# A change to a kernel

A Trainium2 kernel in Tile for eight cores. Each change is traced through the code before it is run; then its result is given, and at the end why.

## The inputs

From the reference program:

~~~python
kernel_name = 'mk_decoder_postln_d1_seqx_r8_bb0b5a'
~~~

The reference program's inputs, by name, type and shape, before any split over the cores:

~~~text
x: bfloat16 [16, 128, 128]
ctx_1024: bfloat16 [16, 128, 128]
L0_attn_Wq: bfloat16 [128, 128]
L0_attn_bq: bfloat16 [128]
L0_attn_Wk: bfloat16 [128, 128]
L0_attn_bk: bfloat16 [128]
L0_attn_Wv: bfloat16 [128, 128]
L0_attn_bv: bfloat16 [128]
L0_attn_Wo: bfloat16 [128, 128]
L0_attn_bo: bfloat16 [128]
L0_attn_Weq: bfloat16 [128, 128]
L0_attn_beq: bfloat16 [128]
L0_attn_Wek: bfloat16 [128, 128]
L0_attn_bek: bfloat16 [128]
L0_attn_amp_w: bfloat16 [16, 128]
L0_attn_amp_b: bfloat16 [16]
L0_attn_ph_w: bfloat16 [16, 128]
L0_attn_ph_b: bfloat16 [16]
L0_attn_mix_w: bfloat16 [16, 8, 8]
L0_attn_mix_b: bfloat16 [16, 8]
L0_attn_ln_g: bfloat16 [128]
L0_attn_ln_b: bfloat16 [128]
L0_xattn_Wq: bfloat16 [128, 128]
L0_xattn_bq: bfloat16 [128]
L0_xattn_Wk: bfloat16 [128, 128]
L0_xattn_bk: bfloat16 [128]
L0_xattn_Wv: bfloat16 [128, 128]
L0_xattn_bv: bfloat16 [128]
L0_xattn_Wo: bfloat16 [128, 128]
L0_xattn_bo: bfloat16 [128]
L0_ffn_gate_w: bfloat16 [16, 128]
L0_ffn_w1: bfloat16 [16, 128, 64]
L0_ffn_w3: bfloat16 [16, 128, 64]
L0_ffn_w2: bfloat16 [16, 64, 128]
~~~

## The kernel

This version passes the check below.

~~~python
from contextlib import ExitStack
import ml_dtypes
import numpy as np
from concourse import mybir
from concourse.libnrt import PhysicalAddress, get_dma_mask_from_physical, logical_to_physical_core_id
BF = mybir.dt.bfloat16
FH = mybir.dt.float16
F32 = mybir.dt.float32
I32 = mybir.dt.int32
ALU = mybir.AluOpType
AF = mybir.ActivationFunctionType
ET = mybir.EngineType
P = 128
H = 16
HD = 8
ISC = float(1.0 / np.sqrt(8.0))
RHI = 1e25
RT = float(np.sqrt(128.0))
R130 = float(np.sqrt(128.0 / 130.0))
def input_shard_spec():
    s = (("core_a", "core_b", "hbm"), None, None)
    return {"x": s, "ctx_1024": s}
def _tables():
    p = np.arange(P)
    mask4 = ((p[:, None] % 32) // 8 == np.arange(4)[None, :]).astype(np.float32)
    blk = ((p[:, None] // 8) == np.arange(H)[None, :]).astype(np.float32)
    sel = np.zeros((P, 8, P), np.float32)
    for a in range(8):
        for q in range(P):
            sel[2 * a + q // 64, a, q] = 1.0
    pos = 2 * (p % 64) + p // 64
    dec = 0.5 * np.exp(-0.1 * np.abs(pos[:, None] - pos[None, :]).astype(np.float32))
    bf = ml_dtypes.bfloat16
    return np.concatenate([mask4, blk], axis=1).astype(bf), sel.reshape(P, 1024).astype(bf), dec.astype(np.float32)
def _eps_cols():
    e = np.sqrt(64e-5)
    a = np.float16(e)
    return float(a), float(np.float16(e - float(a)))
def kernel(tc, ins, outs):
    nc = tc.nc
    out = outs[0]
    V, S, G, T = nc.vector, nc.scalar, nc.gpsimd, nc.tensor
    tb_np, sel_np, dec_np = _tables()
    tb_d = nc.inline_tensor(tb_np, name="c_tb")
    sel_d = nc.inline_tensor(sel_np, name="c_sel")
    dec_d = nc.inline_tensor(dec_np, name="c_dec")
    with (
        tc.sbuf_pool(name="const", bufs=1) as cp,
        tc.sbuf_pool(name="work", bufs=1) as wp,
        tc.sbuf_pool(name="exps", bufs=8) as ep,
        tc.psum_pool(name="sc", bufs=4) as scp,
        tc.psum_pool(name="mm", bufs=4) as mp,
        tc.manual_schedule(),
        ExitStack() as stack,
    ):
        def row(ap):
            return ap.rearrange("(o p) -> o p", o=1)
        def col(ap):
            return ap.rearrange("(p o) -> p o", o=1)
        A = lambda k: ins["L0_attn_" + k]
        X = lambda k: ins["L0_xattn_" + k]
        def load(eng, name, shape, src, dt=BF):
            t = cp.tile(shape, dt, name=name)
            eng.dma_start(out=t[:], in_=src)
            return t
        S.preload_act_table_set("silu_and_others")
        br = cp.tile([P, 160], BF, name="br")
        V.memset(br[:], 0.0)
        ones = cp.tile([P, 256], BF, name="ones")
        V.memset(ones[:], 1.0)
        apb = br[:, 0:32]
        xvrow = br[:, 32:160]
        sp, gp = nc.sync, nc.gpsimd
        x_sb = load(sp, "x_sb", [P, 2, P], ins["x"][:, :, :].rearrange("b t d -> t b d"))
        ident = cp.tile([P, P], BF, name="ident")
        G.memset(ident[:], 1.0)
        G.affine_select(out=ident[:], in_=ident[:], pattern=[[-1, P]], compare_op=ALU.is_equal, fill=0.0, base=0, channel_multiplier=1)
        Weq = load(gp, "Weq", [P, P], A("Weq")[:, :])
        tb = load(gp, "tb", [P, 20], tb_d[:, :])
        Wek = load(sp, "Wek", [P, P], A("Wek")[:, :])
        beq = load(gp, "beq", [P, 1], col(A("beq")[:]))
        bek = load(gp, "bek", [P, 1], col(A("bek")[:]))
        Wk = load(sp, "Wk", [P, P], A("Wk")[:, :])
        Wq = load(sp, "Wq", [P, P], A("Wq")[:, :])
        apw = cp.tile([32, P], BF, name="apw")
        sp.dma_start(out=apw[0:16, :], in_=A("amp_w")[:, :])
        sp.dma_start(out=apw[16:32, :], in_=A("ph_w")[:, :])
        gp.dma_start(out=apb[0:1, 0:16], in_=row(A("amp_b")[:]))
        gp.dma_start(out=apb[0:1, 16:32], in_=row(A("ph_b")[:]))
        bqc = load(gp, "bqc", [P, 1], col(A("bq")[:]))
        mixn = load(sp, "mixn", [P, HD], A("mix_w").rearrange("h o d -> (h o) d"))
        dec = load(sp, "dec", [P, P], dec_d[:, :], F32)
        Wv = load(sp, "Wv", [P, P], A("Wv")[:, :])
        rv = cp.tile([P, 256], BF, name="rv")
        bd = cp.tile([P, H, HD], BF, name="bd")
        G.tensor_tensor(bd[:], mixn[:].unsqueeze(1).to_broadcast([P, H, HD]), tb[:, 4:20].unsqueeze(2).to_broadcast([P, H, HD]), ALU.mult)
        G.tensor_copy(rv[:, 0:P], ident[:])
        bvc = load(gp, "bvc", [P, 1], col(A("bv")[:]))
        mbc = load(gp, "mbc", [P, 1], A("mix_b")[:, :].rearrange("h (d o) -> (h d) o", o=1))
        Wo = load(sp, "Wo", [P, P], A("Wo")[:, :])
        c_sb = load(sp, "c_sb", [P, 2, P], ins["ctx_1024"][:, :, :].rearrange("b t d -> t b d"))
        xWk = load(sp, "xWk", [P, P], X("Wk")[:, :])
        xWv = load(sp, "xWv", [P, P], X("Wv")[:, :])
        lnb = load(sp, "lnb", [P, P], row(A("ln_b")[:]).to_broadcast([P, P]))
        lng = load(sp, "lng", [P, P], row(A("ln_g")[:]).to_broadcast([P, P]))
        xWq = load(sp, "xWq", [P, P], X("Wq")[:, :])
        xWo = load(sp, "xWo", [P, P], X("Wo")[:, :])
        gw = load(sp, "gw", [16, P], ins["L0_ffn_gate_w"][:, :])
        boc = load(sp, "boc", [P, 1], col(A("bo")[:]))
        xbqc = load(sp, "xbqc", [P, 1], col(X("bq")[:]))
        sp.dma_start(out=xvrow[0:1, :], in_=row(X("bv")[:]))
        xboc = load(sp, "xboc", [P, 1], col(X("bo")[:]))
        w2 = load(sp, "w2", [P, 8, P], ins["L0_ffn_w2"][:, :, :].rearrange("(a e) i o -> (e i) a o", e=2))
        sel = load(sp, "sel", [P, 8, P], sel_d[:, :].rearrange("e (a q) -> e a q", a=8))
        w1 = load(sp, "w1", [P, 16, 64], ins["L0_ffn_w1"][:, :, :].rearrange("e h i -> h e i"))
        w3 = load(sp, "w3", [P, 16, 64], ins["L0_ffn_w3"][:, :, :].rearrange("e h i -> h e i"))
        pid = cp.tile([P, P], BF, name="pid")
        V.tensor_copy(pid[:].rearrange("p (s t) -> p s t", s=2), ident[:].rearrange("p (t s) -> p s t", s=2))
        nhz = cp.tile([P, 2], F32, name="nhz")
        V.memset(nhz[:, 0:1], -0.5)
        V.memset(nhz[:, 1:2], 0.0)
        nhalf = nhz[:, 0:1]
        vaug = wp.tile([P, 2, H, 9], FH, name="vaug")
        V.memset(vaug[:, :, :, 8:9], 1.0)
        v2aug = wp.tile([P, 2, H, 9], FH, name="v2aug")
        V.memset(v2aug[:, :, :, 8:9], 1.0)
        ea, eb = _eps_cols()
        epsc = cp.tile([P, 2], FH, name="epsc")
        V.memset(epsc[:], 0.0)
        for r, e in ((0, ea), (32, eb)):
            V.memset(epsc[r : r + 1, 0:1], e)
            V.memset(epsc[r : r + 1, 1:2], -e)
        em = [wp.tile([P, P], BF, name=f"em{b}") for b in range(2)]
        for b in range(2):
            V.memset(em[b][:], 0.0)
        every = wp.tile([64, 2, 8, 256], BF, name="every")
        FILL = {"s0": 2, "s1": 8, "x10": 15, "x11": 1, "c0": 2, "c1": 2, "x20": 2, "x21": 4, "ctx1": 6, "gpt1": 6, "q20": 4, "q21": 3}
        def warm(ap, n):
            for _ in range(n):
                T.matmul(ap, lhsT=ones[:, 0:P], rhs=ones[:, 0:P], start=True, stop=True, skip_group_check=True)
        def warmt(ap, n):
            idn = identh if ap.dtype == FH else ident
            for _ in range(n):
                T.transpose(ap, idn[:], idn[:])
        def tps(srcs, name="ps_t", dt=BF, idn=None):
            ps = mp.tile([P, len(srcs), P], dt, name=name, tag="mm")
            for i, s in enumerate(srcs):
                T.transpose(ps[:, i, : s.shape[0]], s, ident[: s.shape[0], : s.shape[0]])
            return ps
        def flat(t):
            return t.rearrange("p a b -> p (a b)")
        identh = cp.tile([P, P], FH, name="identh")
        V.tensor_copy(identh[:], ident[:])
        cen = cp.tile([P, P], BF, name="cen")
        V.tensor_scalar(cen[:], ident[:], -1.0 / P, None, ALU.add)
        cenh = cp.tile([P, P], FH, name="cenh")
        V.tensor_scalar(cenh[:], ident[:], -1.0 / P, None, ALU.add)
        xT = cp.tile([P, 2, P], BF, name="xT")
        xTf = flat(xT[:])
        psx = mp.tile([P, 2, P], F32, name="psx", tag="mm")
        warm(psx[:, 0, :], 16)
        for b in range(2):
            T.matmul(psx[:, b, :], lhsT=x_sb[:, b, :], rhs=pid[:], start=True, stop=True)
        V.tensor_copy(xT[:], psx[:])
        wA = cp.tile([P, 2, P], BF, name="wA")
        peq = scp.tile([P, 256], F32, name="peq", tag="sc")
        pek = scp.tile([P, 256], F32, name="pek", tag="sc")
        ps = mp.tile([P, 2, P], BF, name="ps_t", tag="mm")
        T.transpose(ps[:, 0, :], Wek[:], ident[:])
        warm(peq[:, 0:P], 3)
        T.transpose(ps[:, 1, :], Weq[:], ident[:])
        S.copy(wA[:], ps[:])
        maskrep = cp.tile([P, 4, P], FH, name="maskrep")
        V.tensor_copy(maskrep[:], tb[:, 0:4].unsqueeze(2).to_broadcast([P, 4, P]))
        warm(peq[:, 0:P], 5)
        for i, t in ((1, peq), (0, pek)):
            T.matmul(t[:], lhsT=wA[:, i, :], rhs=xTf, start=True, stop=True, skip_group_check=True)
        ekT = wp.tile([P, 256], FH, name="ekT")
        eqT = wp.tile([P, 256], FH, name="eqT")
        qT = wp.tile([P, 256], FH, name="qT")
        kT = wp.tile([P, 256], FH, name="kT")
        eqm = [wp.tile([P, 4, P], FH, name=f"eqm{b}") for b in range(2)]
        qm = [wp.tile([P, 4, P], FH, name=f"qm{b}") for b in range(2)]
        q2m = [wp.tile([P, 4, P], FH, name=f"q2m{b}") for b in range(2)]
        def masked(eng, dst, src):
            eng.tensor_tensor(dst[:], src.unsqueeze(1).to_broadcast([P, 4, P]), maskrep[:], ALU.mult)
        S.activation(eqT[:], peq[:], AF.Identity, bias=beq[:])
        wA2 = cp.tile([P, 2, P], BF, name="wA2")
        ps = tps([Wk[:], Wq[:]])
        S.activation(ekT[:], pek[:], AF.Identity, bias=bek[:])
        S.copy(wA2[:], ps[:])
        masked(V, eqm[0], eqT[:, 0:P])
        ps = tps([apw[:]])
        apT = cp.tile([P, 32], BF, name="apT")
        S.copy(apT[:], ps[:, 0, 0:32])
        pk_ = mp.tile([P, 256], F32, name="pk_", tag="mm")
        pq_ = mp.tile([P, 256], F32, name="pq_", tag="mm")
        mmp = [mp, "mm"]
        sct = {}
        ctxt = {}
        def hslice(j):
            return slice(32 * j, 32 * j + 32)
        def E(b, j):
            sc = scp.tile([P, 4, P], F32, name="sc", tag="sc")
            sct[b, j] = sc
            T.matmul(sc[:], lhsT=ekT[hslice(j), b * P : b * P + P], rhs=eqm[b][hslice(j)], start=True, stop=False, skip_group_check=True)
        def M(b, j):
            sc = sct[b, j]
            V.tensor_tensor(sc[:], sc[:], dec[:].unsqueeze(1).to_broadcast([P, 4, P]), ALU.mult)
        exs = {}
        def SM(b, j):
            sc = sct[b, j]
            T.matmul(sc[:], lhsT=kT[hslice(j), b * P : b * P + P], rhs=qm[b][hslice(j)], start=False, stop=True, skip_group_check=True)
        def EX(b, j):
            ex = ep.tile([P, 4, P], BF, name="ex")
            exs[b, j] = ex
            S.activation(ex[:], sct[b, j][:], AF.Exp, scale=ISC)
        def AVn(b):
            ctxt[b] = mmp[0].tile([P, H, 9], F32, name="ctx", tag=mmp[1])
        def AV(b, j, va):
            for h in range(4):
                T.matmul(ctxt[b][:, 4 * j + h, :], lhsT=exs[b, j][:, h, :], rhs=va[:, b, 4 * j + h, :], start=True, stop=True)
        def CS(b, js=range(4)):
            for j in js:
                sc = scp.tile([P, 4, P], F32, name="sc", tag="sc")
                T.matmul(sc[:], lhsT=k2T[hslice(j), b * P : b * P + P], rhs=q2m[b][hslice(j)], start=True, stop=True, skip_group_check=True)
                sct[b, j] = sc
        def CX(b, j):
            ex = ep.tile([P, 4, P], BF, name="ex")
            exs[b, j] = ex
            S.activation(ex[:], sct[b, j][:], AF.Exp, scale=ISC)
        rall = wp.tile([P, 4, H], F32, name="rall")
        t12 = wp.tile([P, 2, 2, H, HD], F32, name="t12")
        D = {}
        def n1(b, slot, name):
            ctx = ctxt[b]
            r = rall[:, slot, :]
            V.reciprocal(r, ctx[:, :, 8:9].rearrange("p h o -> p (h o)"))
            cn = wp.tile([P, H, HD], FH, name="cn_" + name)
            V.tensor_tensor(cn[:], ctx[:, :, 0:8], r.unsqueeze(2).to_broadcast([P, H, HD]), ALU.mult)
            D["cn", name] = cn
        def nT(name):
            pt = mmp[0].tile([P, P], FH, name="pt", tag=mmp[1])
            if mmp[1] == "mm":
                warmt(pt[:], FILL.get(name, 0))
            T.transpose(pt[:], D["cn", name][:].rearrange("p h d -> p (h d)"), identh[:])
            D["pt", name] = pt
        def n2(name, eng=None):
            ct = wp.tile([P, P], FH, name="ct_" + name)
            (S.copy if eng is S else V.tensor_copy)(ct[:], D["pt", name][:])
            D["ct", name] = ct
        def opre(name, res_l, res_r, bc, pool=None, tag=None):
            po = (pool or mmp[0]).tile([P, 130], F32, name="po", tag=tag or mmp[1])
            T.matmul(po[:, 128:130], lhsT=ones[:, 0:P], rhs=epsc[:], start=True, stop=True, skip_group_check=True)
            T.matmul(po[:, 0:P], lhsT=res_l, rhs=res_r, start=True, stop=False, skip_group_check=True)
            T.matmul(po[:, 0:P], lhsT=bc[:].to_broadcast([P, P]), rhs=cen[:], start=False, stop=False, skip_group_check=True)
            D["po", name] = po
        def opr(name, wo):
            T.matmul(D["po", name][:, 0:P], lhsT=D["ct", name][:], rhs=wo, start=False, stop=True, skip_group_check=True)
        def rstd(name):
            po = D["po", name]
            junk = wp.tile([P, 130], BF, name="jk_" + name)
            ss = wp.tile([P, 1], F32, name="ss_" + name)
            S.activation(junk[:], po[:], AF.Square, accum_out=ss[:])
            rs = wp.tile([P, 1], F32, name="rs_" + name)
            G.tensor_tensor(rs[:], ss[:], nhalf, ALU.pow)
            D["rs", name] = rs
        def rstd2(name, ks=range(3)):
            if 0 in ks:
                st = D["st", name] = wp.tile([P, 6], F32, name="st_" + name)
                V.bn_stats(st[:], D["po", name][:])
            if 1 in ks:
                mv = D["mv", name] = wp.tile([P, 2], F32, name="mv_" + name)
                V.bn_aggr(mv[:], D["st", name][:])
            if 2 in ks:
                rs = D["rs", name] = wp.tile([P, 1], F32, name="rs_" + name)
                G.tensor_tensor(rs[:], D["mv", name][:, 1:2], nhalf, ALU.pow)
        x1T = wp.tile([P, 2, P], FH, name="x1T")
        x2T = wp.tile([P, 2, P], FH, name="x2T")
        res = wp.tile([P, 2, P], BF, name="res")
        def z1(b):
            z = wp.tile([P, P], F32, name=f"z{b}")
            V.tensor_tensor(z[:], D["po", f"s{b}"][:, 0:P], lngs[:], ALU.mult)
            D["z", b] = z
        def z2(b):
            z = D["z", b]
            V.scalar_tensor_tensor(z[:], z[:], D["rs", f"s{b}"][:], xb[:, b, :], ALU.mult, ALU.add)
        def z3(b):
            st = wp.tile([P, 6], F32, name=f"st{b}")
            V.bn_stats(st[:], D["z", b][:])
            D["st", b] = st
        def z4(b):
            mv = wp.tile([P, 2], F32, name=f"mv{b}")
            V.bn_aggr(mv[:], D["st", b][:])
            D["mv", b] = mv
        def z5(b):
            r2 = wp.tile([P, 1], F32, name=f"r2{b}")
            ve = wp.tile([P, 1], F32, name=f"ve{b}")
            V.tensor_scalar(ve[:], D["mv", b][:, 1:2], 1e-5, None, ALU.add)
            G.tensor_tensor(r2[:], ve[:], nhalf, ALU.pow)
            D["r2", b] = r2
        def x1n(b):
            x1 = wp.tile([P, P], FH, name=f"x1{b}")
            V.tensor_scalar(x1[:], D["z", b][:], D["mv", b][:, 0:1], D["r2", b][:], ALU.subtract, ALU.mult)
            pt = mmp[0].tile([P, P], FH, name="pt", tag=mmp[1])
            if mmp[1] == "mm":
                warmt(pt[:], FILL.get(f"x1{b}", 0))
            T.transpose(pt[:], x1[:], identh[:])
            D["pt", f"x1{b}"] = pt
        def x1t(b):
            V.tensor_copy(x1T[:, b, :], D["pt", f"x1{b}"][:])
            pq2 = mmp[0].tile([P, P], F32, name="pq2", tag=mmp[1])
            if mmp[1] == "mm":
                warm(pq2[:], FILL.get(f"q2{b}", 0))
            T.matmul(pq2[:], lhsT=xWqT[:], rhs=x1T[:, b, :], start=True, stop=True)
            D["pq2", b] = pq2
        def q2(b):
            V.scalar_tensor_tensor(q2m[b][:], D["pq2", b][:].unsqueeze(1).to_broadcast([P, 4, P]), xbqc[:], maskrep[:], ALU.add, ALU.mult)
        def x2n(b):
            x2 = wp.tile([P, P], FH, name=f"x2{b}")
            V.tensor_scalar(x2[:], D["po", f"c{b}"][:, 0:P], D["rs", f"c{b}"][:], R130, ALU.mult, ALU.mult)
            pt = mmp[0].tile([P, P], FH, name="pt", tag=mmp[1])
            if mmp[1] == "mm":
                warmt(pt[:], FILL.get(f"x2{b}", 0))
            T.transpose(pt[:], x2[:], identh[:])
            D["pt", f"x2{b}"] = pt
        def x2t(b):
            V.tensor_copy(x2T[:, b, :], D["pt", f"x2{b}"][:])
        def g1(b):
            pl = mmp[0].tile([P, 16], F32, name="pl", tag=mmp[1])
            T.matmul(pl[:], lhsT=x2T[:, b, :], rhs=gwT[:], start=True, stop=True)
            m8 = wp.tile([P, 8], F32, name=f"m8{b}")
            V.max(m8[:], pl[:])
            t = wp.tile([P, 16], F32, name=f"t{b}")
            S.activation(t[:], pl[:], AF.Tanh, scale=-1.0, bias=m8[:, 0:1])
            D["g", b] = (pl, m8, t)
        def g2(b, k):
            pl, m8, t = D["g", b]
            if k == 0:
                D["dn", b] = wp.tile([P, 16], F32, name=f"dn{b}")
                D["ev", b] = wp.tile([P, 16], F32, name=f"ev{b}")
                D["sm", b] = wp.tile([P, 1], F32, name=f"sm{b}")
            dn, ev, sm = D["dn", b], D["ev", b], D["sm", b]
            if k == 0:
                V.tensor_scalar(dn[:], t[:], 1.0, None, ALU.add)
            elif k == 1:
                V.reciprocal(dn[:], dn[:])
            elif k == 2:
                V.scalar_tensor_tensor(dn[:], t[:], 1.0, dn[:], ALU.subtract, ALU.mult)
            elif k == 3:
                V.scalar_tensor_tensor(ev[:], pl[:], m8[:, 3:4], dn[:], ALU.is_ge, ALU.mult, accum_out=sm[:])
            elif k == 4:
                V.reciprocal(sm[:], sm[:])
            else:
                V.tensor_scalar(em[b][:, 0:16], ev[:], sm[:], None, ALU.mult)
        def g3a(b):
            pt = mmp[0].tile([P, P], BF, name="pt", tag=mmp[1])
            if mmp[1] == "mm":
                warmt(pt[:], FILL.get(f"gpt{b}", 0))
            T.transpose(pt[:], em[b][:], ident[:])
            D["gpt", b] = pt
        def g3b(b):
            scT = wp.tile([P, P], BF, name=f"scT{b}")
            V.tensor_copy(scT[:], D["gpt", b][:])
            D["scT", b] = scT
        def gu(b, c, n):
            t = scp.tile([P, 4, P], F32, name=n, tag="sc")
            D[n, b, c] = t
            w = w1 if n == "g" else w3
            for k in range(4):
                a = 4 * c + k
                T.matmul(t[:, k, :], lhsT=w[:, 2 * a : 2 * a + 2, :].rearrange("p e i -> p (e i)"), rhs=x2T[:, b, :], start=True, stop=True)
        def silu(b, c):
            sg = wp.tile([P, 4, P], BF, name=f"sg{b}{c}")
            S.activation(sg[:], D["g", b, c][:], AF.Silu)
            D["sg", b, c] = sg
        def uev(b, c):
            ue = wp.tile([P, 4, P], BF, name=f"ue{b}{c}")
            S.copy(ue[:], D["u", b, c][:])
            D["ue", b, c] = ue
        def mulu(b, c, eng=V):
            sg = D["sg", b, c]
            u = D["ue", b, c] if ("ue", b, c) in D else D["u", b, c]
            eng.tensor_tensor(sg[:], sg[:], u[:], ALU.mult)
        def pbm(b, c):
            pb = mmp[0].tile([P, 4, P], F32, name="pb", tag=mmp[1])
            for k in range(4):
                T.matmul(pb[:, k, :], lhsT=sel[:, 4 * c + k, :], rhs=D["scT", b][:], start=True, stop=True)
            D["pb", b, c] = pb
        def actm(b, c, ks=range(4), src=None):
            if ks[0] == 0:
                D["act", b, c] = wp.tile([P, 4, P], BF, name=f"act{b}{c}")
            k = slice(ks[0], ks[-1] + 1)
            V.tensor_tensor(D["act", b, c][:, k], D["sg", b, c][:, k], (src or D["pb", b, c])[:, k], ALU.mult)
        def pbev(b, c):
            t = wp.tile([P, 4, P], BF, name=f"pbe{b}{c}")
            S.copy(t[:], D["pb", b, c][:])
            return t
        def fpre(b, po=None):
            po = po or mmp[0].tile([P, 130], F32, name="po", tag=mmp[1])
            T.matmul(po[:, 128:130], lhsT=ones[:, 0:P], rhs=epsc[:], start=True, stop=True, skip_group_check=True)
            T.matmul(po[:, 0:P], lhsT=x2T[:, b, :], rhs=cenh[:], start=True, stop=False, skip_group_check=True)
            D["po", f"f{b}"] = po
        def w2m(b, c):
            po = D["po", f"f{b}"]
            for k in range(4):
                T.matmul(po[:, 0:P], lhsT=D["act", b, c][:, k, :], rhs=w2c[:, 4 * c + k, :], start=False, stop=c == 1 and k == 3, skip_group_check=True)
        def fin(b):
            V.tensor_scalar(res[:, b, :], D["po", f"f{b}"][:, 0:P], D["rs", f"f{b}"][:], RT, ALU.mult, ALU.mult)
        def send(b):
            recv = cc.sems[b]
            for arm in tc.SwitchCoreId([ET.Pool], n=128):
                rank = arm.logical % 8
                base = arm.logical - rank
                phys = [logical_to_physical_core_id(base + r, arm.node_id_4, trn_type="TRN2") for r in range(8)]
                masks = [get_dma_mask_from_physical(p, phys[0]) for p in phys]
                pa = PhysicalAddress.from_phys(phys[0])
                for i in range(2):
                    cc.remote_dma(every[:, b, rank, i * P : i * P + P], res[64 * i : 64 * i + 64, b, :], remote_sem=recv,
                                  pid=pa.pnc, routing_id=pa.rid, dma_engine_mask=masks[rank])
                if rank == 0:
                    cc.wait_inc(recv, 2 * sum(bin(m).count("1") for m in masks), acquire=[every[:]])
            ov = out[:, :, :].rearrange("(r b) (p s) d -> b p r (s d)", b=2, s=2)
            st = (nc.scalar if b else nc.sync).dma_start(out=ov[b], in_=every[:, b])
            if b == 1:
                tc.declare_no_dep(st.ins, D["store"], reason="the two stores write disjoint rows of out")
            D["store"] = st.ins
        def guard():
            ok = wp.tile([P, 64], BF, name="ok")
            lo = wp.tile([P, 64], BF, name="lo")
            rf = rall[:].rearrange("p s h -> p (s h)")
            G.tensor_scalar(lo[:], rf, 1e-30, None, ALU.is_ge)
            G.tensor_scalar(ok[:], rf, RHI, None, ALU.is_le)
            G.tensor_tensor(ok[:], ok[:], lo[:], ALU.mult)
            D["ok"] = ok
        def guard2():
            pc = mp.tile([1, 64], F32, name="pc", tag="mm")
            T.matmul(pc[:], lhsT=ones[:, 0:1], rhs=D["ok"][:], start=True, stop=True)
            jk = wp.tile([1, 64], F32, name="jk_ok")
            fl = wp.tile([1, 1], F32, name="fl")
            S.activation(jk[:], pc[:], AF.Copy, accum_out=fl[:])
            D["fl"] = fl
        def softq(b, j, sc, ctx, va):
            mx = wp.tile([P, 4], F32, name="mx")
            V.tensor_reduce(mx[:], sc[:], mybir.AxisListType.X, ALU.max)
            V.tensor_scalar(mx[:], mx[:], -ISC, None, ALU.mult)
            ex = ep.tile([P, 4, P], BF, name="ex")
            for m in range(4):
                S.activation(ex[:, m, :], sc[:, m, :], AF.Exp, scale=ISC, bias=mx[:, m : m + 1])
            tp = scp.tile([P, 4, P], BF, name="tp", tag="sc")
            for m in range(4):
                T.transpose(tp[:, m, :], ex[:, m, :], ident[:])
            ext = ep.tile([P, 4, P], BF, name="ex")
            V.tensor_copy(ext[:], tp[:])
            for m in range(4):
                T.matmul(ctx[:, 4 * j + m, :], lhsT=ext[:, m, :], rhs=va[:, b, 4 * j + m, :], start=True, stop=True)
        def slow():
            mmp[0], mmp[1] = scp, "sc"
            S.preload_act_table_set("exp_and_others")
            km1 = wp.tile([P, 4, P], FH, name="km1")
            km2 = wp.tile([P, 4, P], FH, name="km2")
            q2T = wp.tile([P, P], FH, name="q2T")
            for b in range(2):
                bs = slice(b * P, b * P + P)
                ctx = flat(D["pb", 1, b][:])[:, 0:144].rearrange("p (h d) -> p h d", d=9)
                ctxt[b] = ctx
                masked(V, km1, ekT[:, bs])
                masked(V, km2, kT[:, bs])
                for j in range(4):
                    sc = scp.tile([P, 4, P], F32, name="sc", tag="sc")
                    T.matmul(sc[:], lhsT=eqT[hslice(j), bs], rhs=km1[hslice(j)], start=True, stop=False, skip_group_check=True)
                    V.tensor_tensor(sc[:], sc[:], dec[:].unsqueeze(1).to_broadcast([P, 4, P]), ALU.mult)
                    T.matmul(sc[:], lhsT=qT[hslice(j), bs], rhs=km2[hslice(j)], start=False, stop=True, skip_group_check=True)
                    softq(b, j, sc, ctx, vaug)
                n1(b, b, f"s{b}")
                nT(f"s{b}")
                n2(f"s{b}")
                opre(f"s{b}", xT[:, b, :], cen[:], boc)
                opr(f"s{b}", wOc[:])
                rstd(f"s{b}")
                z1(b)
                z2(b)
                z3(b)
                z4(b)
                z5(b)
                x1n(b)
                x1t(b)
                S.activation(q2T[:], D["pq2", b][:], AF.Identity, bias=xbqc[:])
                masked(V, km1, k2T[:, bs])
                for j in range(4):
                    sc = scp.tile([P, 4, P], F32, name="sc", tag="sc")
                    T.matmul(sc[:], lhsT=q2T[hslice(j)], rhs=km1[hslice(j)], start=True, stop=True, skip_group_check=True)
                    softq(b, j, sc, ctx, v2aug)
                n1(b, 2 + b, f"c{b}")
                nT(f"c{b}")
                n2(f"c{b}")
                opre(f"c{b}", x1T[:, b, :], cenh[:], xboc)
                opr(f"c{b}", xWoc[:])
                rstd2(f"c{b}")
                x2n(b)
                x2t(b)
            S.preload_act_table_set("silu_and_others")
            for b in range(2):
                g1(b)
                for k in range(6):
                    g2(b, k)
                g3a(b)
                g3b(b)
                fpre(b, D["po", f"f{b}"])
                for c in range(2):
                    gu(b, c, "g")
                    gu(b, c, "u")
                    silu(b, c)
                    uev(b, c)
                    mulu(b, c)
                    pbm(b, c)
                    actm(b, c)
                    w2m(b, c)
            rstd("f0")
            fin(0)
            mmp[0], mmp[1] = mp, "mm"
        pap = mp.tile([P, 2, 2, 16], F32, name="pap", tag="mm")
        psm = mp.tile([P, P], F32, name="psm", tag="mm")
        warm(psm[:], 5)
        for j in range(4):
            E(0, j)
        for b in range(2):
            o = pap[:, b].rearrange("p a h -> p (a h)")
            T.matmul(o, lhsT=xT[:, b, :], rhs=apT[:], start=True, stop=False, skip_group_check=True)
            T.matmul(o, lhsT=ones[:, 0:P], rhs=apb, start=False, stop=True, skip_group_check=True)
        T.matmul(pk_[:], lhsT=wA2[:, 0, :], rhs=xTf, start=True, stop=True, skip_group_check=True)
        T.matmul(pq_[:], lhsT=wA2[:, 1, :], rhs=xTf, start=True, stop=True, skip_group_check=True)
        T.matmul(psm[:], lhsT=bd[:].rearrange("p h d -> p (h d)"), rhs=ident[:], start=True, stop=True)
        ta = wp.tile([P, 2, 16], F32, name="ta")
        th = wp.tile([P, 2, 16], F32, name="th")
        s1 = wp.tile([P, 2, 16], F32, name="s1")
        s2 = wp.tile([P, 2, 16], F32, name="s2")
        S.activation(th[:], pap[:, :, 1, :], AF.Tanh)
        S.activation(ta[:], pap[:, :, 0, :], AF.Tanh, scale=0.5)
        S.activation(s1[:], th[:], AF.Sin, scale=3.1415925)
        S.activation(s2[:], th[:], AF.Sin, scale=3.1415925 / 2)
        S.copy(kT[:], pk_[:])
        S.activation(qT[:], pq_[:], AF.Identity, bias=bqc[:])
        S.preload_act_table_set("exp_and_others")
        M(0, 0)
        M(0, 1)
        V.tensor_copy(rv[:, P:256], psm[:])
        psv = mp.tile([P, 256], F32, name="psv", tag="mm")
        warm(psv[:, 0:P], 6)
        T.matmul(psv[:], lhsT=Wv[:], rhs=rv[:], start=True, stop=True)
        wV = cp.tile([P, 256], FH, name="wV")
        S.copy(wV[:], psv[:])
        masked(G, eqm[1], eqT[:, P:256])
        c12 = wp.tile([P, 2, 2, 16], F32, name="c12")
        aa = wp.tile([P, 2, 16], F32, name="aa")
        G.tensor_scalar(aa[:], ta[:], 1.0, 0.15, ALU.add, ALU.mult)
        G.tensor_tensor(s2[:], s2[:], s2[:], ALU.mult)
        G.tensor_scalar(s2[:], s2[:], -2.0, 1.0, ALU.mult, ALU.add)
        G.tensor_tensor(c12[:, :, 0, :], s2[:], aa[:], ALU.mult)
        G.tensor_tensor(c12[:, :, 1, :], s1[:], aa[:], ALU.mult)
        lngs = cp.tile([P, P], F32, name="lngs")
        G.tensor_scalar(lngs[:], lng[:], RT, None, ALU.mult)
        G.memset(every[:, 0].rearrange("p r f -> p (r f)").bitcast(F32), 0.0)
        masked(V, qm[0], qT[:, 0:P])
        psw = mp.tile([P, P], F32, name="psw", tag="mm")
        pvs = [mp.tile([P, 256], F32, name="pv", tag="mm") for _ in range(2)]
        def pvpre(b):
            pv = pvs[b]
            T.matmul(pv[:], lhsT=bvc[:].to_broadcast([P, P]), rhs=rv[:], start=True, stop=False, skip_group_check=True)
            T.matmul(pv[:, 128:256], lhsT=mbc[:].to_broadcast([P, P]), rhs=ident[:], start=False, stop=False, skip_group_check=True)
        def pvm(b):
            T.matmul(pvs[b][:], lhsT=xT[:, b, :], rhs=wV[:], start=False, stop=True, skip_group_check=True)
        pvpre(0)
        pvpre(1)
        SM(0, 0)
        SM(0, 1)
        warm(psw[:], 6)
        EX(0, 0)
        M(0, 2)
        M(0, 3)
        EX(0, 1)
        wB = cp.tile([P, 2, P], BF, name="wB")
        psB = mp.tile([P, 2, P], BF, name="ps_t", tag="mm")
        wOc = cp.tile([P, P], FH, name="wOc")
        T.transpose(psB[:, 0, :], xWk[:], ident[:])
        T.transpose(psB[:, 1, :], xWv[:], ident[:])
        pvm(0)
        pvm(1)
        warm(psw[:], 3)
        masked(V, qm[1], qT[:, P:256])
        def vmix1(b):
            sup = pvs[b][:, 128:256].rearrange("p (h d) -> p h d", d=8)
            for a, lo, hi, off in ((1, 1, 8, -1), (1, 0, 1, 7), (0, 0, 8, 0)):
                V.tensor_tensor(t12[:, b, a, :, lo:hi], sup[:, :, lo + off : hi + off],
                                c12[:, b, a, :].unsqueeze(2).to_broadcast([P, H, hi - lo]), ALU.mult)
            G.tensor_tensor(t12[:, b, 0], t12[:, b, 0], t12[:, b, 1], ALU.add)
        def vmix3(b):
            V.tensor_tensor(vaug[:, b, :, 0:8], pvs[b][:, 0:128].rearrange("p (h d) -> p h d", d=8), t12[:, b, 0], ALU.add)
        vmix1(0)
        SM(0, 2)
        SM(0, 3)
        EX(0, 2)
        vmix1(1)
        E(1, 0)
        EX(0, 3)
        M(1, 0)
        warm(psw[:], 7)
        E(1, 1)
        M(1, 1)
        vmix3(0)
        E(1, 2)
        warm(psw[:], 5)
        T.matmul(psw[:], lhsT=Wo[:], rhs=cen[:], start=True, stop=True)
        S.copy(wB[:], psB[:])
        SM(1, 0)
        E(1, 3)
        EX(1, 0)
        S.copy(wOc[:], psw[:])
        M(1, 2)
        SM(1, 1)
        EX(1, 1)
        M(1, 3)
        AVn(0)
        for j in range(4):
            AV(0, j, vaug)
        cT = cp.tile([P, 2, P], BF, name="cT")
        ps = tps([c_sb[:, 0, :], c_sb[:, 1, :]])
        S.copy(cT[:], ps[:])
        AVn(1)
        SM(1, 2)
        EX(1, 2)
        G.memset(every[:, 1].rearrange("p r f -> p (r f)").bitcast(F32), 0.0)
        cc = stack.enter_context(tc.collective(replica_groups=[list(range(8))], shared_outs=[every[:]], sems=2))
        SM(1, 3)
        EX(1, 3)
        n1(0, 0, "s0")
        opre("s0", xT[:, 0, :], cen[:], boc, scp, "sc")
        psb = scp.tile([P, 2, P], F32, name="psb", tag="sc")
        T.matmul(psb[:], lhsT=pid[:], rhs=x_sb[:], start=True, stop=False)
        T.matmul(psb[:], lhsT=ident[:], rhs=lnb[:].unsqueeze(1).to_broadcast([P, 2, P]), start=False, stop=True)
        xb = wp.tile([P, 2, P], F32, name="xb")
        S.copy(xb[:], psb[:])
        nT("s0")
        vmix3(1)
        n2("s0")
        warm(flat(ctxt[1][:])[:, 0:P], 7)
        opr("s0", wOc[:])
        for j in range(4):
            AV(1, j, vaug)
        rstd("s0")
        z1(0)
        n1(1, 1, "s1")
        nT("s1")
        opre("s1", xT[:, 1, :], cen[:], boc, scp, "sc")
        z2(0)
        z3(0)
        n2("s1")
        opr("s1", wOc[:])
        z4(0)
        z5(0)
        rstd("s1")
        psw = tps([xWq[:]])
        xWqT = cp.tile([P, P], BF, name="xWqT")
        S.copy(xWqT[:], psw[:, 0, :])
        pk2 = mp.tile([P, 256], F32, name="pk2", tag="mm")
        T.matmul(pk2[:], lhsT=wB[:, 0, :], rhs=flat(cT[:]), start=True, stop=True)
        k2T = wp.tile([P, 256], FH, name="k2T")
        S.copy(k2T[:], pk2[:])
        xWoc = cp.tile([P, P], FH, name="xWoc")
        psw = mp.tile([P, P], F32, name="psw", tag="mm")
        T.matmul(psw[:], lhsT=xWo[:], rhs=cen[:], start=True, stop=True)
        S.copy(xWoc[:], psw[:])
        psw = tps([gw[:]])
        gwT = cp.tile([P, 16], BF, name="gwT")
        S.activation(gwT[:], psw[:, 0, 0:16], AF.Copy, scale=0.5)
        w2j = wp.tile([P, P], BF, name="w2j")
        w2s = cp.tile([P, 8, 1], F32, name="w2s")
        for a in range(4):
            S.activation(w2j[:], w2[:, a, :], AF.Copy, scale=1.0 / P, accum_out=w2s[:, a, :])
        z1(1)
        x1n(0)
        z2(1)
        z3(1)
        x1t(0)
        z4(1)
        z5(1)
        for a in range(4, 8):
            S.activation(w2j[:], w2[:, a, :], AF.Copy, scale=1.0 / P, accum_out=w2s[:, a, :])
        q2(0)
        pv2 = mp.tile([P, 2, P], F32, name="pv2", tag="mm")
        warm(pv2[:, 0, :], 9)
        CS(0)
        x1n(1)
        for b in range(2):
            T.matmul(pv2[:, b, :], lhsT=ones[:, 0:P], rhs=xvrow, start=True, stop=False, skip_group_check=True)
            T.matmul(pv2[:, b, :], lhsT=cT[:, b, :], rhs=wB[:, 1, :], start=False, stop=True, skip_group_check=True)
        x1t(1)
        for j in range(4):
            CX(0, j)
        V.tensor_copy(v2aug[:, :, :, 0:8], pv2[:].rearrange("p b (h d) -> p b h d", d=8))
        q2(1)
        w2c = cp.tile([P, 8, P], FH, name="w2c")
        for a in range(0, 8, 2):
            G.tensor_tensor(w2c[:, a : a + 2], w2[:, a : a + 2], w2s[:, a : a + 2].to_broadcast([P, 2, P]), ALU.subtract)
        AVn(0)
        warm(flat(ctxt[0][:])[:, 0:P], 4)
        AV(0, 0, v2aug)
        AV(0, 1, v2aug)
        CS(1, range(3))
        AV(0, 2, v2aug)
        AV(0, 3, v2aug)
        CS(1, [3])
        n1(0, 2, "c0")
        opre("c0", x1T[:, 0, :], cenh[:], xboc)
        nT("c0")
        n2("c0")
        AVn(1)
        warm(flat(ctxt[1][:])[:, 0:P], 8)
        opr("c0", xWoc[:])
        CX(1, 0)
        CX(1, 1)
        CX(1, 2)
        CX(1, 3)
        S.preload_act_table_set("silu_and_others")
        rstd2("c0")
        warm(flat(ctxt[1][:])[:, 0:P], FILL["ctx1"])
        for j in range(4):
            AV(1, j, v2aug)
        n1(1, 3, "c1")
        guard()
        opre("c1", x1T[:, 1, :], cenh[:], xboc)
        nT("c1")
        x2n(0)
        n2("c1")
        x2t(0)
        opr("c1", xWoc[:])
        rstd2("c1", [0])
        g1(0)
        rstd2("c1", [1, 2])
        gu(0, 0, "g")
        gu(0, 0, "u")
        silu(0, 0)
        g2(0, 0)
        g2(0, 1)
        gu(0, 1, "g")
        gu(0, 1, "u")
        uev(0, 0)
        x2n(1)
        g2(0, 2)
        g2(0, 3)
        x2t(1)
        g2(0, 4)
        g2(0, 5)
        silu(0, 1)
        uev(0, 1)
        mulu(0, 0, G)
        mulu(0, 1, G)
        g1(1)
        gu(1, 0, "g")
        g3a(0)
        g3b(0)
        silu(1, 0)
        gu(1, 0, "u")
        uev(1, 0)
        g2(1, 0)
        g2(1, 1)
        g2(1, 2)
        pbm(0, 0)
        pbm(0, 1)
        g2(1, 3)
        actm(0, 0, range(2))
        g2(1, 4)
        actm(0, 0, range(2, 4))
        g2(1, 5)
        mulu(1, 0, G)
        gu(1, 1, "g")
        silu(1, 1)
        gu(1, 1, "u")
        uev(1, 1)
        g3a(1)
        g3b(1)
        mulu(1, 1, G)
        pbm(1, 0)
        actm(0, 1)
        actm(1, 0)
        pbm(1, 1)
        fpre(0)
        w2m(0, 0)
        w2m(0, 1)
        pbe = pbev(1, 1)
        rstd("f0")
        guard2()
        actm(1, 1, src=pbe)
        fpre(1)
        w2m(1, 0)
        w2m(1, 1)
        fin(0)
        bad = nc.values_load(D["fl"][0:1, 0:1].bitcast(I32), min_val=0, max_val=0x46000000, engines=[ET.DVE, ET.Activation, ET.PE, ET.Pool],
                             skip_runtime_bounds_check_because="a sum of 8192 flags, 0x46000000 as a float when all hold")
        with tc.If(bad < 0x46000000, preferred_fallthrough_block=False):
            slow()
        rstd("f1")
        fin(1)
        send(0)
        send(1)
~~~

## The check

Each version is built for the chip and then run in the instruction-level simulator with its race detector on. The run must end, and the outputs must be finite and agree with the reference within bounds. A version can fail by a data race, a semaphore race, a deadlock, NaN or inf, wrong values, a read of memory that it has not written, or a refusal by the build. The simulator fills memory that was never written with NaN and refuses most reads of bytes that still belong to an earlier tile. Tile gives a tile its slot at its first write; tiles of one tag take their slots in the order in which the code first writes them, while other ready work may be reordered; a deadlock over slots is found when the kernel is built.

## Change 1, to the kernel above

~~~diff
--- before.py
+++ after.py
@@ -758,41 +758,40 @@
         g1(1)
         gu(1, 0, "g")
         g3a(0)
+        gu(1, 0, "u")
+        gu(1, 1, "g")
+        silu(1, 0)
+        g2(1, 0)
         g3b(0)
-        silu(1, 0)
-        gu(1, 0, "u")
-        uev(1, 0)
-        g2(1, 0)
         g2(1, 1)
         g2(1, 2)
+        uev(1, 0)
         pbm(0, 0)
         pbm(0, 1)
+        gu(1, 1, "u")
         g2(1, 3)
+        g2(1, 4)
         actm(0, 0, range(2))
-        g2(1, 4)
-        actm(0, 0, range(2, 4))
         g2(1, 5)
         mulu(1, 0, G)
-        gu(1, 1, "g")
         silu(1, 1)
-        gu(1, 1, "u")
         uev(1, 1)
         g3a(1)
+        actm(0, 0, range(2, 4))
         g3b(1)
+        actm(0, 1)
         mulu(1, 1, G)
         pbm(1, 0)
-        actm(0, 1)
+        fpre(0)
+        w2m(0, 0)
         actm(1, 0)
         pbm(1, 1)
-        fpre(0)
-        w2m(0, 0)
         w2m(0, 1)
-        pbe = pbev(1, 1)
         rstd("f0")
-        guard2()
-        actm(1, 1, src=pbe)
         fpre(1)
         w2m(1, 0)
+        guard2()
+        actm(1, 1)
         w2m(1, 1)
         fin(0)
         bad = nc.values_load(D["fl"][0:1, 0:1].bitcast(I32), min_val=0, max_val=0x46000000, engines=[ET.DVE, ET.Activation, ET.PE, ET.Pool],
~~~

### Trace

1. The diff, in its own order, is one hunk:
 - `gu(1, 0, "u")`, `gu(1, 1, "g")`, `silu(1, 0)` and `g2(1, 0)` move between `g3a(0)` and `g3b(0)` (tag "sc", 4 slots, and SBUF).
 - `uev(1, 0)` moves behind `g2(1, 2)`, and `gu(1, 1, "u")` behind `pbm(0, 1)`.
 - `g2(1, 4)` moves ahead of the first half of `actm(0, 0)`. The second half moves behind `g3a(1)`, and `actm(0, 1)` behind `g3b(1)`.
 - `fpre(0)` and `w2m(0, 0)` move ahead of `pbm(1, 1)` (tag "mm", 4 slots).
 - `pbe = pbev(1, 1)` goes; `actm(1, 1)` now reads PSUM `D["pb", 1, 1]`.
 - `guard2()` moves behind `fpre(1)` and `w2m(1, 0)`, so tile `pc` (tag "mm") is first written after `po` of f1.

2. Tag "sc". The order of first writes is g00, u00, g01, u01, g10, u10, g11, u11. g10 needs g00's slot, freed by `silu(0, 0)`. u10 needs u00's (`uev(0, 0)`), g11 needs g01's (`silu(0, 1)`), and u11 needs u01's (`uev(0, 1)`). All four readers are written before `g1(1)`. Does any PE write stand ahead of its own releaser? No; those lines are untouched and earlier.

3. Names on the gate path. `g2(1, 0)` needs `D["g", 1]`, set by `g1(1)` above it. `mulu(1, 0, G)` follows both `silu(1, 0)` and `uev(1, 0)`, so it takes `ue` from SBUF and GpSimd never reads PSUM. `mulu(1, 1, G)` likewise follows `uev(1, 1)`.

4. Halves of `act`. `actm(0, 0, range(2))` creates the tile, and `actm(0, 0, range(2, 4))` fills the rest before `w2m(0, 0)`. `actm(0, 1)` comes before `w2m(0, 1)`, and `actm(1, 0)` before `w2m(1, 0)`. Each read has its writer above it.

5. The new operand: `actm(1, 1)` multiplies SBUF `sg` by PSUM `pb` on VectorE. The Trainium skill's PSUM page allows that engine one tensor input from PSUM, which is what is used here. The output is SBUF bf16. Legal.

6. Tag "mm", order of first writes from `g1(1)` on: pl1, gpt0, pb00, pb01, gpt1, pb10, po_f0, pb11, po_f1, pc. With four slots:
 - pl1, gpt0, pb00, pb01 fill a set.
 - gpt1 takes gpt0's slot; its last reader is `g3b(0)`, earlier.
 - pb10 takes pl1's; `g2(1, 3)`, earlier.
 - po_f0 takes pb00's; the second half of `actm(0, 0)` is earlier.
 - pb11 takes gpt1's; `g3b(1)` is earlier.
 - po_f1 takes pb01's; `actm(0, 1)` is earlier.
 - pc then needs one of pb10, po_f0, pb11, po_f1.

7. Is any of those four free by then? pb10 is last read on the main path by `actm(1, 0)`, but `slow()` has `ctx = flat(D["pb", 1, b][:])...`, which writes and reads pb10 (b=0) and pb11 (b=1). So both stay held into the `tc.If`. po_f0 is read by `fin(0)` and reused by `fpre(b, D["po", f"f{b}"])` in `slow()`. po_f1 still awaits `w2m(1, 1)`, `slow()` and `rstd("f1")`. None is released before the `If`.

8. Can the `If` run before pc? `bad = nc.values_load(D["fl"]...)` needs `fl`, which `S.activation(jk[:], pc[:], ...)` writes from pc. So pc's first write waits for a release behind the `If`, and the `If` waits for pc. `w2m(1, 1)` also stands behind pc's matmul on PE. The cycle is closed.

9. Could the earlier order have carried the same count? There the order was pb10, pb11, po_f0, pc, po_f1: pc held the fourth slot only until its activation, and po_f1 followed into it. Five tiles fitted because pc was dead first. The new order makes po_f1 live before pc, so five are live at once in four slots. Nor can `slow()` relieve it: it stands inside the `tc.If`, which waits for pc.

10. Weighing: steps 2 to 5 close. Step 6 to 8 is certain on any schedule, since first writes of a tag follow code order. The forecast is a slot deadlock at build, with `pc` in `guard2` waiting for an "mm" slot.

Verdict before the run: it deadlocks (chance of passing: 3 in 100).

### Result

The version deadlocked.

~~~text
concourse.bass_interp.DeadlockException: Deadlock detected!
Tile pc_935 (needed by I-936, InstMatmult from kernel.py::438) is waiting for a slot of tag 'mm' of pool 'mm' (bufs=4); all of that tag's slots are held by pb_900, pb_914, po_905, po_928.
If the tiles on a line above must be live at the same time, raise bufs= for their tag or give some of them another tag.
Core 0, ins I-939, InstActivation from kernel.py::441 deadlocked waiting for instruction I-936, InstMatmult from kernel.py::438 to complete in instruction I-939
Core 0, ins I-942, InstMatmult from kernel.py::407 deadlocked waiting for instruction I-936, InstMatmult from kernel.py::438 to start in instruction I-942
Core 0, ins I-943, InstMatmult from kernel.py::407 deadlocked waiting for instruction I-942, InstMatmult from kernel.py::407 to start in instruction I-943
Core 0, ins I-944, InstMatmult from kernel.py::407 deadlocked waiting for instruction I-943, InstMatmult from kernel.py::407 to start in instruction I-944
Core 0, ins I-948, InstTensorLoad from kernel.py::797 deadlocked waiting for instruction I-939, InstActivation from kernel.py::441 to complete in instruction I-948
Core 0, ins I-949, InstTensorLoad from kernel.py::797 deadlocked waiting for instruction I-939, InstActivation from kernel.py::441 to complete in instruction I-949
Core 0, ins I-950, InstTensorLoad from kernel.py::797 deadlocked waiting for instruction I-945, InstMatmult from kernel.py::407 to start in instruction I-950
Core 0, ins I-951, InstTensorLoad from kernel.py::797 deadlocked waiting for instruction I-939, InstActivation from /op
~~~

## Trying a fix

Steps 6 to 8 found it: pc_935, needed by I-936, is the fifth live "mm" tile; pb_900, pb_914, po_905 and po_928 are pb10, pb11, po_f0 and po_f1. Activation I-939 waits, and InstTensorLoad I-948 behind it. Tag "sc" has dead tiles there, so the moved `guard2()` can stay.

~~~diff
--- before.py
+++ after.py
@@ -435,5 +435,5 @@
             D["ok"] = ok
         def guard2():
-            pc = mp.tile([1, 64], F32, name="pc", tag="mm")
+            pc = scp.tile([1, 64], F32, name="pc", tag="sc")
             T.matmul(pc[:], lhsT=ones[:, 0:1], rhs=D["ok"][:], start=True, stop=True)
             jk = wp.tile([1, 64], F32, name="jk_ok")
~~~

In tag "sc", pc is first written after u11 and takes g10's slot, whose reader `silu(1, 0)` is earlier. Tag "mm" then carries exactly four held tiles into the `If`. The activation frees pc before `bad` exists, so `slow()` still finds its four "sc" slots. pc fits one bank and its matmul starts its own group. The remaining risk is a fault hidden behind the deadlock, such as the PSUM read in `actm(1, 1)`, which step 5 found legal. Chance of passing: 93 in 100.

The patched version passed the check.

The run confirms that with `pc` under tag "sc" the kernel builds, ends and agrees with the reference; the patched version was not run on a chip. The patch cures the fault for the check and keeps every moved line, `guard2()` included. It costs one "sc" slot until the activation on `pc`. That `pc` takes g10's slot is not shown by the run. Placing `guard2()` ahead of `fpre(1)` is another place to mend.

## Why change 1 failed

The rule that decides the case comes from the message's `bufs=4` and the settled slot order: a tile whose reader feeds the condition of a `tc.If` has to get its slot without waiting for a tile that is held into that `tc.If`. In the first kernel `guard2()` preceded `fpre(1)`, so the activation on `pc` had released its slot before the last po needed one.

On a chip. The build stops while the instructions are being ordered, so no program exists and nothing reaches a chip.

The trace in hindsight. The step that decided it is 7, with 6 and 8: the four holders it lists are the four in the message, and `pc` is the waiting tile. Recounted, ten first writes from `g1(1)` on and five tiles live in four slots both hold. The patched version keeps `actm(1, 1)` reading PSUM without `pbev`, and the moved `gu`, `silu` and `uev` lines, so the check accepts what steps 2, 3 and 5 closed.

To carry over. When the order of first writes within a tag changes, count which tiles of that tag are already held for a later branch at each first write. A tile that feeds that branch's condition is safe only if those held tiles leave it a slot.
